# A change to a kernel

A Trainium2 kernel in raw Bass. Each change is traced through the code before it is run; then its result is given, and at the end why.

## The inputs

From the reference program:

~~~python
kernel_name = 'mk_prb_d1_jaxref_r4_f24f47'
~~~

The reference program's inputs, by name, type and shape:

~~~text
L0_attn_x: float32 [16, 1024, 256]
L0_attn_w_qkv: float32 [768, 256]
L0_attn_b_qkv: float32 [768]
L0_attn_w_out: float32 [256, 256]
L0_attn_b_out: float32 [256]
L0_ffn_base_w: float32 [256, 256]
L0_ffn_base_b: float32 [256]
L0_ffn_lora_A: float32 [256, 8]
L0_ffn_lora_B: float32 [8, 8, 256]
L0_ffn_router_w: float32 [8, 256]
L0_ffn_router_b: float32 [8]
~~~

## The kernel

This version passes the check below. Parts that the changes do not touch are left out, as marked.

~~~python
from contextlib import ExitStack
import concourse.bass as bass
from concourse import mybir
B, T, D, H, DH = 16, 1024, 256, 16, 16
E, R = 8, 8
SCALING = 2.0
EPS = 1e-5
SCORE_SCALE = DH ** -0.5
P = 128
BLK = T // P
KD = D // P
HALF = T // 2
QH = 4
QUADS = H // QH
VC = DH + 1
NML = R + E
PARTS = 3
STACK = 6 * DH
MROWS = STACK + PARTS
Q_PART = (0, 0, 1, 0, 1, 2)
K_PART = (0, 1, 0, 2, 1, 0)
MASKED = -1e30
REGIONS = []
PV_UNITS = []
for _half in range(2):
    for _kind, _j in [("A", j) for j in range(4 * _half + 1)] + [("B", 4 * _half + 1), ("C", 4 * _half + 2)]:
        _n = 1 if _kind == "C" else 2
        PV_UNITS.append((_half, _kind, _j, list(range(len(REGIONS), len(REGIONS) + _n))))
        REGIONS += [(_kind, _half, _j, 2 * a) for a in range(_n)]
NREG = len(REGIONS)
SLOTS = NREG * QUADS
MASK_REGIONS = [r for r, (kind, half, j, _) in enumerate(REGIONS) if j >= 4 * half]
EXP_RING, MAX_RING, PT_RING, LAG = 3, 3, 12, 3
PV_AT = [(u[3][-1] + LAG) % NREG for u in PV_UNITS]
HALF_END = [max(u[3][-1] for u in PV_UNITS if u[0] == h) for h in range(2)]
MAX_BANKS = []
for _i in range(BLK):
    _c0 = min(_i + 1, 4) * P
    _n = min(QH, HALF // _c0)
    MAX_BANKS += [(_i, 0, 0, _c0, list(range(a, a + _n))) for a in range(0, QH, _n)]
    if _i >= 4:
        _c1 = (_i - 3) * P
        _n = min(QH, HALF // _c1)
        MAX_BANKS += [(_i, 1, HALF, _c1, list(range(a, a + _n))) for a in range(0, QH, _n)]
NMAX = len(MAX_BANKS)
MT_SLOT = 13
assert 2 * NREG % PT_RING == 0 and 2 * NREG % EXP_RING == 0
UNIT = ((18, 21), (27, 28), (34, 35), (41, 42))
T_AT = (5, 8, 10, 12)
TASKS = sorted(
    [(2, "stack3", 3)]
    + [(s, "load_ln", c) for c, s in enumerate((0, 0, 5, 8))] + [(s, "stats", c) for c, s in enumerate((2, 4, 7, 9))]
    + [(s, "norm", c) for c, s in enumerate((4, 7, 9, 11))] + [(s, "T", c) for c, s in enumerate(T_AT)]
    + [(14 + c, "O", c) for c in range(4)] + [(15 + c, "store", c) for c in range(4)] + [(28, "load_x", 0)]
    + [(UNIT[u // 2][u % 2], "QK", u) for u in range(8)]
    + [(e, "rotated", u) for u, (_, e) in enumerate(UNIT)] + [(e + 2, "part0", u) for u, (_, e) in enumerate(UNIT)]
    + [(e + 2, "left0", u) for u, (_, e) in enumerate(UNIT)] + [(e + 4, "part1", u) for u, (_, e) in enumerate(UNIT)]
    + [(e + 4, "left1", u) for u, (_, e) in enumerate(UNIT)] + [(e + 5, "write", u) for u, (_, e) in enumerate(UNIT)]
    + [(s, "V", i) for i, s in enumerate((23, 26, 32, 33, 39, 50, 51, 52))]
    + [(48, "stack", 0), (50, "stack", 1), (58, "stack", 2)]
    + [(53, "gate_logits", 0), (54, "gate_exp", 0), (56, "gates", 0), (58, "GT", 0)] + [(49 + 2 * c, "bias", c) for c in range(4)]
    + [(s, "F", c) for c, s in enumerate((60, 63, 68, 69))]
)
LOAD = {"O": (0.9, 0.7), "stats": (0.0, 1.0), "norm": (0.0, 0.5), "T": (0.9, 0.0), "QK": (1.8, 1.4), "V": (1.0, 0.6),
        "gates": (0.0, 1.2), "gate_logits": (0.0, 0.3), "GT": (0.9, 0.0), "F": (2.6, 0.7)}
PV_LOAD = {"A": 1.8, "B": 1.9, "C": 1.0}
MAX_WINDOWS = [(0, 13), (13, 31), (31, 49), (53, 67)]
def spread_max():
    load = [[0.5, 0.9 if s % NREG == 6 else 0.0] for s in range(SLOTS)]
    for s, k, _ in TASKS:
        for n in range(2):
            load[s][n] += LOAD.get(k, (0.0, 0.0))[n]
    for g in range(QUADS):
        for _, k, _, regions in PV_UNITS:
            load[g * NREG + (regions[-1] + LAG) % NREG][0] += PV_LOAD[k]
    table = [(s // NREG, range(0)) for s in range(SLOTS)]
    for g, (start, end) in enumerate(MAX_WINDOWS):
        count = [0] * SLOTS
        for _ in range(NMAX):
            s = min(range(start, end), key=lambda n: (max(load[n][0] + 0.28, load[n][1] + 0.62) - max(load[n]), max(load[n])))
            count[s] += 1
            load[s][0] += 0.28
            load[s][1] += 0.62
        for s in range(start, end):
            table[s] = (g, range(sum(count[:s]), sum(count[:s + 1])))
    return table
MAX_AT = spread_max()
BANK_KINDS = ("O", "T", "QK", "V", "GT", "F", "MT")
MTS = [(18 * g + MT_SLOT, "MT", g) for g in range(QUADS)]
BANK_ORDER = [(k, i) for s, k, i in sorted(TASKS + MTS, key=lambda x: (x[0], x[1] == "MT")) if k in BANK_KINDS]
NBANK = len(BANK_ORDER)
PERIOD0_ORDER = [x for x in BANK_ORDER if x[0] != "O"]
LAST_ORDER = [x for x in BANK_ORDER if x[0] == "O" or x in [("MT", g) for g in range(QUADS - 1)]]
FIRST_ORDER = [("T", c) for c in range(4)] + [("QK", u) for u in range(8)] + [("V", i) for i in range(BLK)]
FIRST_ORDER += [("GT", 0)] + [("F", c) for c in range(4)] + [("MT", -1)]
NFIRST = len(FIRST_ORDER)
END_BASE = NFIRST - 4 + NBANK * (B - 1) + len(LAST_ORDER)
def attention_ffn_block(nc, x_in, wqk_in, bqk_in, wv_in, bv_in, base_in, wout_in, lora_in, bo_in, bb_in, cos_in, sin_in, out):
    f32, bf16 = mybir.dt.float32, mybir.dt.bfloat16
    ALU, ACT, AX = mybir.AluOpType, mybir.ActivationFunctionType, mybir.AxisListType.X
    x_blocks = x_in.rearrange("b (n p) d -> b p n d", p=P)
    out_blocks = out.rearrange("b (n p) d -> b p n d", p=P)
    parts_dram = [nc.dram_tensor(f"parts{n}_dram", (2, PARTS, P, 2, T), bf16, kind="Internal").ap() for n in range(2)]
    rsum_dram = nc.dram_tensor("rsum_dram", (QH, T), f32, kind="Internal").ap()
    with ExitStack() as ctx:
        def sb(name, shape, dt=f32):
            return ctx.enter_context(nc.sbuf_tensor(name, shape, dt))
        def sem(name):
            return ctx.enter_context(nc.semaphore(name))
# ... lines 110 to 155 left out
        exp_ps = [ctx.enter_context(nc.psum_tensor(f"exp_ps{n}", [P, HALF], f32)) for n in range(EXP_RING)]
        max_ps = [ctx.enter_context(nc.psum_tensor(f"max_ps{n}", [P, HALF], f32)) for n in range(MAX_RING)]
        pv_ps = ctx.enter_context(nc.psum_tensor("pv_ps", [P, HALF], f32))
        misc = ctx.enter_context(nc.psum_tensor("misc", [P, HALF], f32))
# ... lines 160 to 187 left out
        exped = sem("exped")
# ... lines 189 to 199 left out
        NHALF = 2 * NREG
        DIAG = 2 * len(MASK_REGIONS)
        def misc_count(b, kind, idx):
            if b is None:
                return FIRST_ORDER.index((kind, idx))
            if is_zero(b):
                return NFIRST + PERIOD0_ORDER.index((kind, idx))
            order = LAST_ORDER if isinstance(b, int) and b == B - 1 else BANK_ORDER
            return NFIRST - 4 + NBANK * b + order.index((kind, idx))
        def misc_of(bb_, kind, idx):
            return misc_count(None, kind, idx) if isinstance(bb_, int) and bb_ == 0 else misc_count(bb_ - 1, kind, idx)
        def is_zero(v):
            return isinstance(v, int) and v == 0
        def wait_alone(eng, semaphore, count):
            if not isinstance(count, int):
                count = eng.to_reg(count)
            eng.wait_ge(ident_ready, 1)
            eng.wait_ge(semaphore, count)
        def run_periods(eng, first, period, end):
            first()
            period(0, 0)
            with eng.Fori(0, (B - 2) // 2) as i:
                period(i * 2 + 1, 1)
                period(i * 2 + 2, 0)
            period(B - 1, 1)
            end()
        def tasks_at(b, s):
            for slot, kind, idx in TASKS:
                if slot == s:
                    if kind in ("O", "store") and is_zero(b):
                        continue
                    if kind not in ("O", "store", "stack3") and isinstance(b, int) and b == B - 1:
                        continue
                    yield kind, idx
        def has_next(b, g):
            return not (isinstance(b, int) and b == B - 1 and g == QUADS - 1)
        def next_quad(b, g):
            return (b, g + 1) if g < QUADS - 1 else (b + 1, 0)
        def max_before_misc(b, s):
            return 2 + (s % NREG in PV_AT) + any(k in ("O", "QK", "F") for k, _ in tasks_at(b, s))
        def max_banks(b, s):
            return MAX_AT[s][1] if has_next(b, MAX_AT[s][0]) else range(0)
        @block.sync
        def _(sp):
            def load_x(bn, par):
                if not is_zero(bn) and not (isinstance(bn, int) and bn == 1):
                    wait_alone(sp, stored, 64 * (bn - 1))
                sp.dma_start(x[par][:], x_blocks[bn]).then_inc(x_landed[par], 16)
            def load_ln(bn, c):
                if not (is_zero(bn) and c < 2):
                    wait_alone(sp, xn_ready, bn * 4 + c - 1)
                sp.dma_start(x_ln[c % 2][:], x_blocks[bn][:, 2 * c:2 * c + 2, :]).then_inc(ln_landed[c % 2], 16)
            def store(n, bp, par, c):
                wait_alone(sp, misc_drained, n + 1)
                sp.dma_start(out_blocks[bp][:, 2 * c:2 * c + 2, :], x[par][:, 2 * c:2 * c + 2, :]).then_inc(stored, 16)
            def write_parts(bn, par, u):
                qk, half = u // 2, u % 2
                wait_alone(sp, rot_steps, bn * 16 + u * 4 + 4)
                dst = parts_dram[par][qk].rearrange("p q e t -> q p e t")[:, :, :, half * HALF:(half + 1) * HALF]
                for n in range(PARTS):
                    sp.dma_start(dst[:, n], parts[:, n]).then_inc(parts_landed, 16)
            def load_stack(bn, par, g):
                wait_alone(sp, parts_landed, (bn + 1) * 16 * 4 * PARTS)
                if not is_zero(bn):
                    wait_alone(sp, scored, bn * (2 * SLOTS) - 2 * SLOTS + NHALF * (g + 1))
                for st, qk, order in ((qs[g], 0, Q_PART), (ks[g], 1, K_PART)):
                    for c, part in enumerate(order):
                        src = parts_dram[par][qk, part].rearrange("(h d) e t -> h (d e) t", h=H)[g * QH:(g + 1) * QH]
                        sp.dma_start(st[c * DH:(c + 1) * DH, :, :], src.rearrange("h r t -> r h t")).then_inc(stack_landed[g], 16)
            def max_rows(bt, g):
                wait_alone(sp, mrow_ready, bt * QUADS + g + 1)
                for c in range(PARTS):
                    sp.dma_start(qs[g][STACK + c:STACK + c + 1, :, :], mrow[:, c, :]).then_inc(rows_landed[g], 16)
            def half_out(b, g, half):
                hh = g // 2
                if half == 0 and g % 2 == 0:
                    if not (is_zero(b) and hh == 0):
                        if not is_zero(b):
                            wait_alone(sp, misc_filled, misc_count(b, "O", 3) + 1)
                wait_alone(sp, evacuated, b * 8 + g * 2 + half + 1)
                if half == 0 and not (is_zero(b) and g == 0):
                    wait_alone(sp, recip_ready, b * QUADS + g)
                for a in range(QH):
                    row = (g % 2 * QH + a) * DH
                    sp.dma_start(oc[row:row + DH, hh, half * HALF:(half + 1) * HALF], oev[32 * a:32 * a + DH, half, :]).then_inc(halves_landed[half], 16)
                    at = a * BLK + half * (BLK // 2)
                    sp.dma_start(su[at:at + BLK // 2, :], oev[32 * a + DH:32 * a + VC, half, :]).then_inc(halves_landed[half], 16)
            def sums_out(b, g):
                q = b * QUADS + g
                wait_alone(sp, recip_ready, q + 1)
                if not (is_zero(b) and g == 0):
                    wait_alone(sp, sc_landed, q * 64)
                sp.dma_start(rsum_dram.rearrange("a (c t) -> (a c) t", t=P), su_inv[:, :]).then_inc(rsum_landed, 16)
                wait_alone(sp, rsum_landed, (q + 1) * 16)
                if g % 2 == 0 and not (is_zero(b) and g == 0):
                    wait_alone(sp, attn_ready, b * 2 + g // 2)
                for a in range(QH):
                    row = (g % 2 * QH + a) * DH
                    sp.dma_start(sc[row:row + DH, :], rsum_dram[a:a + 1, :].broadcast_to([DH, T])).then_inc(sc_landed, 16)
# ... lines 299 to 313 left out
            def period(b, par):
                for s in range(SLOTS):
                    g, r = divmod(s, NREG)
                    if g == 0 and r == 3 and not is_zero(b):
                        half_out(b - 1, QUADS - 1, 1)
                    if g == 0 and r == 7 and not is_zero(b):
                        sums_out(b - 1, QUADS - 1)
                    if g > 0 and r == 3:
                        half_out(b, g - 1, 1)
                    if g > 0 and r == 7:
                        sums_out(b, g - 1)
                    if r == 9 and g > 0:
                        half_out(b, g, 0)
                    if g == 1 and r == 1:
                        half_out(b, 0, 0)
                    for kind, idx in tasks_at(b, s):
                        if kind == "stack3":
                            load_stack(b, par, 3)
                        elif kind == "stack":
                            load_stack(b + 1, 1 - par, idx)
                        elif kind == "load_ln":
                            load_ln(b + 1, idx)
                        elif kind == "load_x" and not is_zero(b):
                            load_x(b + 1, 1 - par)
                        elif kind == "store":
                            store(misc_count(b, "O", idx), b - 1, 1 - par, idx)
                        elif kind == "write":
                            write_parts(b + 1, 1 - par, idx)
                    if r == MT_SLOT and has_next(b, g):
                        if g < QUADS - 1:
                            max_rows(b, g + 1)
                        else:
                            max_rows(b + 1, 0)
            def end():
                half_out(B - 1, QUADS - 1, 1)
                sums_out(B - 1, QUADS - 1)
                for c in range(4):
                    store(END_BASE + c, B - 1, 1, c)
                wait_alone(sp, stored, 64 * B)
                wait_alone(sp, rsum_landed, 16 * QUADS * B)
                wait_alone(sp, parts_landed, 16 * 4 * PARTS * B)
            run_periods(sp, first, period, end)
        @block.tensor
        def _(pe):
            def bank_free(n):
                if not is_zero(n):
                    pe.wait_ge(misc_drained, n)
            def nothing():
                pass
            def transposes(bn, c):
                bank_free(misc_of(bn, "T", c))
                pe.wait_ge(xn_ready, bn * 4 + c + 1)
                for k in range(KD):
                    for m in range(2):
                        last = nc.tensor.transpose(misc[:, k * 256 + m * P:k * 256 + (m + 1) * P], xn[c % 2][:, m, k * P:(k + 1) * P], identf[:])
                last.then_inc(misc_filled, 1)
            def project_qk(bn, u, between=nothing):
                bank_free(misc_of(bn, "QK", u))
                tile_, half = 2 * (u // 4) + u % 2, u // 2 % 2
                for k in range(KD):
                    last = nc.tensor.matmul(misc[:, :], wqk[:, k, tile_, :], xnT[:, k, half * HALF:(half + 1) * HALF], start=(k == 0), stop=(k == KD - 1))
                    if k == 0:
                        between()
                last.then_inc(misc_filled, 1)
            def project_v(bn, i):
                bank_free(misc_of(bn, "V", i))
                for k in range(KD):
                    last = nc.tensor.matmul(misc[:, 0:D + NML], xnT[:, k, i * P:(i + 1) * P], wv[:, k, :], start=(k == 0), stop=(k == KD - 1))
                last.then_inc(misc_filled, 1)
            def transpose_gates(bn):
                bank_free(misc_of(bn, "GT", 0))
                pe.wait_ge(gate_steps, bn * 6 + 6)
                for c in range(BLK // 2):
                    last = nc.tensor.transpose(misc[:, c * P:(c + 1) * P], gm[:, 2 * c:2 * c + 2, :, :].rearrange("p n e r -> p (n e r)"), identf[:])
                last.then_inc(misc_filled, 1)
            def ffn(bn, c, between=nothing):
                bank_free(misc_of(bn, "F", c))
                for m in range(2):
                    dst, i = misc[:, m * D:(m + 1) * D], 2 * c + m
                    for k in range(KD):
                        nc.tensor.matmul(dst, xnT[:, k, i * P:(i + 1) * P], base[:, k, :], start=(k == 0), stop=False)
                    last = nc.tensor.matmul(dst, gmT[:, c, :], lora[:, m, :], start=False, stop=True)
                    if m == 0:
                        between()
                last.then_inc(misc_filled, 1)
            def out_product(n, bp, c, between=nothing):
                bank_free(n)
                if c == 0:
                    pe.wait_ge(attn_ready, bp * 2 + 2)
                for m in range(2):
                    i = 2 * c + m
                    for k in range(KD):
                        last = nc.tensor.matmul(misc[:, m * D:(m + 1) * D], oc[:, k, i * P:(i + 1) * P], wout[:, k, :], start=(k == 0), stop=(k == KD - 1))
                    if m == 0:
                        between()
                last.then_inc(misc_filled, 1)
            def transpose_max(n, q):
                bank_free(n)
                pe.wait_ge(rmax_ready, q + 1)
                nc.tensor.transpose(misc[0:QH * BLK, 0:P], rmax[:].rearrange("p h i -> p (h i)"), identf[:]).then_inc(misc_filled, 1)
            def max_bank(bt, g, m):
                i, _, key0, w, heads = MAX_BANKS[m]
                q = bt * QUADS + g
                if m == 0:
                    pe.wait_ge(stack_landed[g], (bt + 1) * 192)
                if not (is_zero(q) and m < MAX_RING):
                    before = m - MAX_RING if m >= MAX_RING else max(n for n in range(NMAX) if n % MAX_RING == m) - NMAX
                    pe.wait_ge(max_reduced, q * NMAX + before + 1)
                bank = max_ps[m % MAX_RING]
                diag = key0 + w == (i + 1) * P
                for n, h in enumerate(heads):
                    last = nc.tensor.matmul(bank[:, n * w:(n + 1) * w], qs[g][0:STACK, h, i * P:(i + 1) * P], ks[g][0:STACK, h, key0:key0 + w], start=True, stop=not diag)
                    if diag:
                        last = nc.tensor.matmul(bank[:, (n + 1) * w - P:(n + 1) * w], identb[:], maskb[:], start=False, stop=True)
                last.then_inc(max_scored, 1)
            def score_bank(b, g, r, a):
                at_quad = 2 * r + a
                n = b * (2 * SLOTS) + g * NHALF + at_quad
                kind, half, j, h0 = REGIONS[r]
                t0 = half * HALF
                if at_quad == 0:
                    pe.wait_ge(rows_landed[g], (b + 1) * 48)
                if not (isinstance(n, int) and n < EXP_RING):
                    pe.wait_ge(exped, n - EXP_RING + 1)
                ps = exp_ps[at_quad % EXP_RING]
                if kind == "A":
                    todo = [(0, h0 + a, j, 0)]
                elif kind == "B":
                    todo = [(0, h0 + a, j, P), (3 * P, h0 + a, j + 2, 3 * P)]
                else:
                    todo = [(h * 2 * P, 2 * a + h, j, 2 * P) for h in range(2)]
                for at, h, jj, f in todo:
                    w = HALF - f
                    last = nc.tensor.matmul(ps[:, at:at + w], ks[g][0:MROWS, h, jj * P:(jj + 1) * P], qs[g][0:MROWS, h, t0 + f:t0 + HALF], start=True, stop=True)
                last.then_inc(scored, 1)
            def pv_unit(b, par, g, unit):
                half, kind, j, regions = unit
                q0 = b * (2 * SLOTS) + g * NHALF
                if regions[0] == 0 and g == 0:
                    pe.wait_ge(v_ready, b * BLK + BLK)
                pe.wait_ge(exped, q0 + 2 * regions[-1] + 2)
                if j >= 4 * half:
                    pe.wait_ge(masked, (b * QUADS + g) * DIAG + 2 * MASK_REGIONS.index(regions[-1]) + 2)
                if j == 0 and not (is_zero(b) and g == 0 and half == 0):
                    pe.wait_ge(evacuated, (b * QUADS + g) * 2 + half)
                for h in range(QH):
                    if kind == "C":
# ... lines 461 to 470 left out
            def late_pv(b, par, s):
                g, r = divmod(s - LAG, NREG)
                for unit in PV_UNITS:
                    if unit[3][-1] == r:
                        pv_unit(b, par, g, unit)
            def first():
                pe.wait_ge(ident_ready, 1)
                pe.wait_ge(weights_landed, 16 * 11)
                for c in range(4):
                    transposes(0, c)
                for u in range(8):
                    project_qk(0, u)
                for i in range(BLK):
                    project_v(0, i)
                transpose_gates(0)
                for c in range(4):
                    ffn(0, c)
                pe.wait_ge(consts_ready, 1)
                for m in range(NMAX):
                    max_bank(0, 0, m)
                transpose_max(misc_count(None, "MT", -1), 0)
            def period(b, par):
                for s in range(SLOTS):
                    g, r = divmod(s, NREG)
                    banks = iter(max_banks(b, s))
                    def one_max():
                        for m in banks:
                            max_bank(*next_quad(b, MAX_AT[s][0]), m)
                            return
                    for a in range(2):
                        score_bank(b, g, r, a)
                        one_max()
                    if s >= LAG:
                        late_pv(b, par, s)
                    elif not is_zero(b):
                        late_pv(b - 1, 1 - par, s + SLOTS)
                    if r in PV_AT:
                        one_max()
                    for kind, idx in tasks_at(b, s):
                        if kind == "O":
                            out_product(misc_count(b, "O", idx), b - 1, idx, one_max)
                        elif kind == "T":
                            transposes(b + 1, idx)
                        elif kind == "QK":
                            project_qk(b + 1, idx, one_max)
                        elif kind == "V":
                            project_v(b + 1, idx)
                        elif kind == "GT":
                            transpose_gates(b + 1)
                        elif kind == "F":
                            ffn(b + 1, idx, one_max)
                    for m in banks:
                        max_bank(*next_quad(b, MAX_AT[s][0]), m)
                    if r == MT_SLOT and has_next(b, g):
                        transpose_max(misc_count(b, "MT", g), b * QUADS + g + 1)
            def end():
                for s in range(LAG):
                    late_pv(B - 1, 1, SLOTS + s)
                for c in range(4):
                    out_product(END_BASE + c, B - 1, c)
            run_periods(pe, first, period, end)
        @block.scalar
        def _(act):
            def drain_misc(dst, n):
                act.wait_ge(misc_filled, n + 1)
                nc.scalar.activation(dst, misc[:, :] if len(dst.shape) == 2 else misc[:, :].rearrange("p (a n) -> p a n", a=dst.shape[1]), ACT.Copy).then_inc(misc_drained, 1)
            def transposed_rows(bn, c):
                drain_misc(xnT[:, :, c * 256:(c + 1) * 256], misc_of(bn, "T", c))
            def transposed_gates(bn):
                drain_misc(gmT[:, :, :], misc_of(bn, "GT", 0))
            def part(bn, u, n):
                if n == 0 and not (is_zero(bn) and u == 0):
                    act.wait_ge(parts_landed, (bn * 4 + u) * 16 * PARTS)
                act.wait_ge(rot_steps, bn * 16 + u * 4 + (2 if n == 0 else 3))
                nc.scalar.activation(parts[:, n, :, :], rot[:, 2 * n:2 * n + 2, :], ACT.Copy).then_inc(cast_steps, 1)
            def gate_exps(bn):
                act.wait_ge(gate_steps, bn * 6 + 2)
                nc.scalar.activation(gexp[:], glog[:], ACT.Exp).then_inc(gate_exp, 1)
            def exp_bank(b, g, r, a):
                at_quad = 2 * r + a
                n = b * (2 * SLOTS) + g * NHALF + at_quad
                act.wait_ge(scored, n + 1)
                if not (isinstance(n, int) and n < PT_RING):
                    act.wait_ge(pv_done, n - PT_RING + 1)
                nc.scalar.activation(pt[at_quad % PT_RING][:], exp_ps[at_quad % EXP_RING][:], ACT.Exp, scale=SCORE_SCALE).then_inc(exped, 1)
            def evacuate(b, g, half):
                act.wait_ge(pv_done, b * (2 * SLOTS) + g * NHALF + 2 * HALF_END[half] + 2)
                if not (is_zero(b) and g == 0):
                    act.wait_ge(halves_landed[half], (b * QUADS + g) * 128)
                nc.scalar.activation(oev[:, half, :], pv_ps[:, :], ACT.Copy).then_inc(evacuated, 1)
            def first():
                for c in range(4):
                    transposed_rows(0, c)
                for u in range(4):
                    part(0, u, 0)
                    part(0, u, 1)
                gate_exps(0)
                transposed_gates(0)
            def period(b, par):
                for s in range(SLOTS):
                    g, r = divmod(s, NREG)
                    for a in range(2):
                        exp_bank(b, g, r, a)
                    if r == LAG + HALF_END[0] + 1:
                        evacuate(b, g, 0)
                    if r == LAG:
                        if g > 0:
                            evacuate(b, g - 1, 1)
                        elif not is_zero(b):
                            evacuate(b - 1, QUADS - 1, 1)
                    for kind, idx in tasks_at(b, s):
                        if kind == "T":
                            transposed_rows(b + 1, idx)
                        elif kind == "GT":
                            transposed_gates(b + 1)
                        elif kind == "part0":
                            part(b + 1, idx, 0)
                        elif kind == "part1":
                            part(b + 1, idx, 1)
                        elif kind == "gate_exp":
                            gate_exps(b + 1)
            def end():
                evacuate(B - 1, QUADS - 1, 1)
            run_periods(act, first, period, end)
        @block.vector
        def _(dve):
            def statistics(bn, c):
                dve.wait_ge(ln_landed[c % 2], bn * 32 + (c // 2) * 16 + 16)
                for m in range(2):
                    last = nc.vector.bn_stats(bst[:, 2 * c + m, :], x_ln[c % 2][:, m, :])
                last.then_inc(stat_steps, 1)
                wait_alone(dve, stat_steps, bn * 4 + c + 1)
                for i in (2 * c, 2 * c + 1):
                    last = nc.vector.bn_aggr(mv[:, i, :], bst[:, i, :])
                last.then_inc(mv_ready, 1)
            def normalise(bn, c):
                dve.wait_ge(rstd_steps, bn * 8 + c * 2 + 2)
                if not (is_zero(bn) and c < 2):
                    n = misc_of(bn, "T", c - 2) if c >= 2 else misc_of(bn - 1, "F", 3)
                    dve.wait_ge(misc_filled, n + 1)
                for m in range(2):
                    i = 2 * c + m
                    last = nc.vector.tensor_scalar(xn[c % 2][:, m, :], x_ln[c % 2][:, m, :], mv[:, i, 0:1], rstd[:, i:i + 1], ALU.subtract, ALU.mult)
                last.then_inc(xn_ready, 1)
            def rotate(bn, u):
                unit, eo, half, tile_ = u // 2, u % 2, u // 2 % 2, 2 * (u // 4) + u % 2
                dve.wait_ge(misc_filled, misc_of(bn, "QK", u) + 1)
                if eo == 0 and not (is_zero(bn) and unit == 0):
                    dve.wait_ge(rot_steps, bn * 16 + unit * 4)
                cols = slice(half * HALF, (half + 1) * HALF)
                for dst, table, at_end in ((0 + eo, (cos, sin)[eo], False), (2 + eo, (sin, cos)[eo], True)):
                    last = nc.vector.scalar_tensor_tensor(rot[:, dst, :], misc[:, :], bqk[:, tile_:tile_ + 1], table[:, cols], ALU.add, ALU.mult)
                    if not at_end:
                        last.then_inc(rot_in, 1)
                last.then_inc(misc_drained, 1)
            def values(bn, par, i):
                dve.wait_ge(misc_filled, misc_of(bn, "V", i) + 1)
                if i == 0 and not is_zero(bn) and not (isinstance(bn, int) and bn == 1):
                    dve.wait_ge(pv_done, bn * (2 * SLOTS) - 2 * SLOTS)
                nc.vector.tensor_tensor(v_aug[par][:, i, :, 0:DH], misc[:, 0:D].rearrange("p (h d) -> p h d", d=DH),
                                        bv[:, 0:D].rearrange("p (h d) -> p h d", d=DH), ALU.add).then_inc(v_ready, 1)
                nc.vector.tensor_tensor(ml[:, i, :], misc[:, D:D + NML], bv[:, D:D + NML], ALU.add).then_inc(misc_drained, 1)
            def gate_logits(bn):
                dve.wait_ge(misc_drained, misc_of(bn, "V", BLK - 1) + 1)
                logits = ml[:, :, R:NML]
                nc.vector.tensor_reduce(gmax[:], logits, AX, ALU.max).then_inc(gate_steps, 1)
                dve.wait_ge(gate_steps, bn * 6 + 1)
                nc.vector.tensor_tensor(glog[:], logits, gmax[:].unsqueeze(2).broadcast_to([P, BLK, E]), ALU.subtract).then_inc(gate_steps, 1)
            def gates(bn):
                dve.wait_ge(gate_exp, bn + 1)
                nc.vector.tensor_reduce(gsum[:], gexp[:], AX, ALU.add).then_inc(gate_steps, 1)
                dve.wait_ge(gate_steps, bn * 6 + 3)
                nc.vector.reciprocal(gmax[:], gsum[:]).then_inc(gate_steps, 1)
                dve.wait_ge(gate_steps, bn * 6 + 4)
                nc.vector.tensor_tensor(gate[:], gexp[:], gmax[:].unsqueeze(2).broadcast_to([P, BLK, E]), ALU.mult).then_inc(gate_steps, 1)
                dve.wait_ge(gate_steps, bn * 6 + 5)
                for i in range(BLK):
                    last = nc.vector.scalar_tensor_tensor(gm[:, i], gate[:, i].unsqueeze(2).broadcast_to([P, E, R]), SCALING,
                                                          ml[:, i, 0:R].unsqueeze(1).broadcast_to([P, E, R]), ALU.mult, ALU.mult)
                last.then_inc(gate_steps, 1)
            def add_ffn(bn, par, c):
                dve.wait_ge(misc_filled, misc_of(bn, "F", c) + 1)
                dve.wait_ge(xb_ready, bn * 4 + c + 1)
                rows = x[par][:, 2 * c:2 * c + 2, :]
                nc.vector.tensor_tensor(rows, misc[:, :].rearrange("p (n d) -> p n d", n=2), rows, ALU.add).then_inc(misc_drained, 1)
            def add_attention(n, bp, par, c):
                dve.wait_ge(misc_filled, n + 1)
                rows = x[par][:, 2 * c:2 * c + 2, :]
                nc.vector.tensor_tensor(rows, misc[:, :].rearrange("p (n d) -> p n d", n=2), rows, ALU.add).then_inc(misc_drained, 1)
            def reduce_bank(bt, g, m):
                i, c, _, w, heads = MAX_BANKS[m]
                q = bt * QUADS + g
                dve.wait_ge(max_scored, q * NMAX + m + 1)
                if m == 0 and not is_zero(q):
                    dve.wait_ge(rmax_ready, q)
                nc.vector.tensor_reduce(pmax[:, heads[0]:heads[-1] + 1, i, c], max_ps[m % MAX_RING][:, 0:len(heads) * w].rearrange("p (h w) -> p h w", w=w),
                                        AX, ALU.max).then_inc(max_reduced, 1)
            def row_max(bt, g):
                q = bt * QUADS + g
                dve.wait_ge(max_reduced, (q + 1) * NMAX)
                nc.vector.tensor_tensor(rmax[:], pmax[:, :, :, 0], pmax[:, :, :, 1], ALU.max).then_inc(rmax_ready, 1)
            def max_parts(n, bt, g):
                q = bt * QUADS + g
                dve.wait_ge(misc_filled, n + 1)
                if not is_zero(q):
                    dve.wait_ge(rows_landed[(g - 1) % QUADS], (bt + 1) * 48 if g > 0 else bt * 48)
                neg = misc[0:QH * BLK, 0:P]
                nc.vector.tensor_scalar(mrow[:, 0, :], neg, -1.0, None, ALU.mult).then_inc(quad_steps, 1)
                dve.wait_ge(quad_steps, q * 2 + 1)
                nc.vector.scalar_tensor_tensor(mres[:], neg, -1.0, mrow[:, 0, :], ALU.mult, ALU.subtract).then_inc(misc_drained, 1)
                dve.wait_ge(misc_drained, n + 1)
                nc.vector.tensor_copy(mrow[:, 1, :], mres[:]).then_inc(quad_steps, 1)
                dve.wait_ge(quad_steps, q * 2 + 2)
                nc.vector.tensor_tensor(mrow[:, 2, :], mres[:], mrow[:, 1, :], ALU.subtract).then_inc(mrow_ready, 1)
            def invert_sums(b, g):
                q = b * QUADS + g
                for half in range(2):
                    dve.wait_ge(halves_landed[half], (q + 1) * 128)
                if not (is_zero(b) and g == 0):
                    dve.wait_ge(rsum_landed, q * 16)
                nc.vector.reciprocal(su_inv[:], su[:]).then_inc(recip_ready, 1)
            def first():
# ... lines 693 to 698 left out
                last.then_inc(consts_ready, 1)
                dve.wait_ge(weights_landed, 16 * 11)
                for c in range(4):
                    statistics(0, c)
                    normalise(0, c)
                for u in range(8):
                    rotate(0, u)
                for i in range(BLK):
                    values(0, 0, i)
                gate_logits(0)
                gates(0)
                for c in range(4):
                    add_ffn(0, 0, c)
                for m in range(NMAX):
                    reduce_bank(0, 0, m)
                row_max(0, 0)
                max_parts(misc_count(None, "MT", -1), 0, 0)
            def period(b, par):
                for s in range(SLOTS):
                    g, r = divmod(s, NREG)
                    banks = max_banks(b, s)
                    first_banks = max_before_misc(b, s)
                    for m in banks[:first_banks]:
                        reduce_bank(*next_quad(b, MAX_AT[s][0]), m)
                    for kind, idx in tasks_at(b, s):
                        if kind == "O":
                            add_attention(misc_count(b, "O", idx), b - 1, 1 - par, idx)
                        elif kind == "stats":
                            statistics(b + 1, idx)
                        elif kind == "norm":
                            normalise(b + 1, idx)
                        elif kind == "QK":
                            rotate(b + 1, idx)
                        elif kind == "V":
                            values(b + 1, 1 - par, idx)
                        elif kind == "gate_logits":
                            gate_logits(b + 1)
                        elif kind == "gates":
                            gates(b + 1)
                        elif kind == "F":
                            add_ffn(b + 1, 1 - par, idx)
                    for m in banks[first_banks:]:
                        reduce_bank(*next_quad(b, MAX_AT[s][0]), m)
                    if banks and banks[-1] == NMAX - 1:
                        row_max(*next_quad(b, MAX_AT[s][0]))
                    if r == 6:
                        if g > 0:
                            invert_sums(b, g - 1)
                        elif not is_zero(b):
                            invert_sums(b - 1, QUADS - 1)
                    if r == MT_SLOT and has_next(b, g):
                        max_parts(misc_count(b, "MT", g), *next_quad(b, g))
            def end():
                invert_sums(B - 1, QUADS - 1)
                for c in range(4):
                    add_attention(END_BASE + c, B - 1, 1, c)
            run_periods(dve, first, period, end)
        @block.gpsimd
        def _(pool):
            def inverse_deviation(bn, c):
                blocks = slice(2 * c, 2 * c + 2)
                wait_alone(pool, mv_ready, bn * 4 + c + 1)
                nc.gpsimd.tensor_scalar(veps[:, blocks], mv[:, blocks, 1], EPS, None, ALU.add).then_inc(rstd_steps, 1)
                pool.wait_ge(rstd_steps, bn * 8 + c * 2 + 1)
                nc.gpsimd.tensor_tensor(rstd[:, blocks], veps[:, blocks], minus_half[:, blocks], ALU.pow).then_inc(rstd_steps, 1)
            def add_biases(bn, par, c):
                pool.wait_ge(x_landed[par], bn * 8 + (8 if par else 16))
                for i in (2 * c, 2 * c + 1):
                    last = nc.gpsimd.tensor_tensor(x[par][:, i, :], x[par][:, i, :], bo[:], ALU.add)
                last.then_inc(xb_ready, 1)
            def rotated(bn, u):
                pool.wait_ge(rot_in, bn * 8 + u * 2 + 2)
                pool.wait_ge(misc_drained, misc_of(bn, "QK", 2 * u + 1) + 1)
                nc.gpsimd.tensor_tensor(rot[:, 0, :], rot[:, 0, :], rot[:, 1, :], ALU.subtract).then_inc(rot_steps, 1)
                pool.wait_ge(rot_steps, bn * 16 + u * 4 + 1)
                nc.gpsimd.tensor_tensor(rot[:, 1, :], rot[:, 2, :], rot[:, 3, :], ALU.add).then_inc(rot_steps, 1)
                pool.wait_ge(rot_steps, bn * 16 + u * 4 + 2)
            def left_over(bn, u, n):
                pool.wait_ge(cast_steps, bn * 8 + u * 2 + n + 1)
                for e in range(2):
                    dst = rot[:, 2 + e, :] if n == 0 else parts[:, 2, e, :]
                    last = nc.gpsimd.tensor_tensor(dst, rot[:, 2 * n + e, :], parts[:, n, e, :], ALU.subtract)
                last.then_inc(rot_steps, 1)
            def mask_bank(b, g, r, a):
                wait_alone(pool, exped, b * (2 * SLOTS) + g * NHALF + 2 * r + a + 1)
                tile_ = pt[(2 * r + a) % PT_RING]
                if REGIONS[r][0] == "A":
                    n, blocks = 1, tile_[:, 0:P]
                elif REGIONS[r][0] == "B":
                    n, blocks = 2, tile_[:, :].rearrange("p (c t) -> p c t", t=P)[:, 0:4:3, :]
                else:
                    n, blocks = 2, tile_[:, :].rearrange("p (h w) -> p h w", h=2)[:, :, 0:P]
                nc.gpsimd.affine_select(out=blocks, in_=blocks, compare_op=ALU.is_ge, fill=0.0, base=0, pattern=[[0, n], [1, P]],
                                        channel_multiplier=-1).then_inc(masked, 1)
            def scale_heads(b, hh):
                pool.wait_ge(sc_landed, (b * QUADS + 2 * hh + 2) * 64)
                for n in range(2):
                    for half in range(2):
                        pool.wait_ge(halves_landed[half], (b * QUADS + 2 * hh + 2) * 128)
                    cols = slice(n * HALF, (n + 1) * HALF)
                    last = nc.gpsimd.tensor_tensor(oc[:, hh, cols], oc[:, hh, cols], sc[:, cols], ALU.mult)
                last.then_inc(attn_ready, 1)
# ... lines 801 to 821 left out
            def period(b, par):
                for s in range(SLOTS):
                    g, r = divmod(s, NREG)
                    if r in MASK_REGIONS:
                        for a in range(2):
                            mask_bank(b, g, r, a)
                    if r == 10 and g == 2:
                        scale_heads(b, 0)
                    if r == 10 and g == 0 and not is_zero(b):
                        scale_heads(b - 1, 1)
                    for kind, idx in tasks_at(b, s):
                        if kind == "stats":
                            inverse_deviation(b + 1, idx)
                        elif kind == "bias":
                            add_biases(b + 1, 1 - par, idx)
                        elif kind == "rotated":
                            rotated(b + 1, idx)
                        elif kind == "left0":
                            left_over(b + 1, idx, 0)
                        elif kind == "left1":
                            left_over(b + 1, idx, 1)
            def end():
                scale_heads(B - 1, 1)
            run_periods(pool, first, period, end)
_INS = ["x_in", "wqk_in", "bqk_in", "wv_in", "bv_in", "base_in", "wout_in", "lora_in", "bo_in", "bb_in", "cos_in", "sin_in"]
def kernel(**inputs):
# ... lines 848 to 850 left out
    def rows_of(a):
        return a.reshape(KD, P, -1).transpose(1, 0, 2)
# ... lines 853 to 857 left out
    angle = np.tile(inv_freq, H)[:, None] * np.arange(T, dtype=np.float32)[None, :]
# ... lines 859 to 877 left out
    for name in _INS:
        a = np.ascontiguousarray(arrays[name])
        given[f"{name}_dram"] = a
        args.append(nc.dram_tensor(f"{name}_dram", a.shape, mybir.dt.from_np(a.dtype), kind="ExternalInput").ap())
    args.append(nc.dram_tensor("out_dram", (B, T, D), mybir.dt.float32, kind="ExternalOutput").ap())
# ... lines 883 to 886 left out
~~~

## The check

Each version is built for the chip and then run in the instruction-level simulator with its race detector on. The run must end, and the outputs must be finite and agree with the reference within bounds. A version can fail by a data race, a semaphore race, a deadlock, NaN or inf, wrong values, a read of memory that it has not written, or a refusal by the build. The simulator fills memory that was never written with NaN and refuses most reads of bytes that still belong to an earlier tile.

## Change 1, to the kernel above

~~~diff
--- before.py
+++ after.py
@@ -43,7 +43,6 @@
         _n = min(QH, HALF // _c1)
         MAX_BANKS += [(_i, 1, HALF, _c1, list(range(a, a + _n))) for a in range(0, QH, _n)]
 NMAX = len(MAX_BANKS)
-MT_SLOT = 13
 assert 2 * NREG % PT_RING == 0 and 2 * NREG % EXP_RING == 0
 UNIT = ((18, 21), (27, 28), (34, 35), (41, 42))
 T_AT = (5, 8, 10, 12)
@@ -61,32 +60,74 @@
     + [(53, "gate_logits", 0), (54, "gate_exp", 0), (56, "gates", 0), (58, "GT", 0)] + [(49 + 2 * c, "bias", c) for c in range(4)]
     + [(s, "F", c) for c, s in enumerate((60, 63, 68, 69))]
 )
-LOAD = {"O": (0.9, 0.7), "stats": (0.0, 1.0), "norm": (0.0, 0.5), "T": (0.9, 0.0), "QK": (1.8, 1.4), "V": (1.0, 0.6),
-        "gates": (0.0, 1.2), "gate_logits": (0.0, 0.3), "GT": (0.9, 0.0), "F": (2.6, 0.7)}
-PV_LOAD = {"A": 1.8, "B": 1.9, "C": 1.0}
-MAX_WINDOWS = [(0, 13), (13, 31), (31, 49), (53, 67)]
-def spread_max():
-    load = [[0.5, 0.9 if s % NREG == 6 else 0.0] for s in range(SLOTS)]
-    for s, k, _ in TASKS:
-        for n in range(2):
-            load[s][n] += LOAD.get(k, (0.0, 0.0))[n]
-    for g in range(QUADS):
-        for _, k, _, regions in PV_UNITS:
-            load[g * NREG + (regions[-1] + LAG) % NREG][0] += PV_LOAD[k]
-    table = [(s // NREG, range(0)) for s in range(SLOTS)]
-    for g, (start, end) in enumerate(MAX_WINDOWS):
-        count = [0] * SLOTS
-        for _ in range(NMAX):
-            s = min(range(start, end), key=lambda n: (max(load[n][0] + 0.28, load[n][1] + 0.62) - max(load[n]), max(load[n])))
-            count[s] += 1
-            load[s][0] += 0.28
-            load[s][1] += 0.62
-        for s in range(start, end):
-            table[s] = (g, range(sum(count[:s]), sum(count[:s + 1])))
-    return table
-MAX_AT = spread_max()
+PE_TIME = {"O": (0.86, 0.86), "T": (0.86,), "QK": (0.88, 0.88), "V": (0.93,), "GT": (0.86,), "F": (1.3, 1.3)}
+DVE_TIME = {"O": 0.6, "stats": 0.82, "norm": 0.64, "QK": 1.32, "V": 0.42, "gate_logits": 0.3, "gates": 1.6, "F": 0.6}
+ACT_TIME = {"T": 0.48, "GT": 0.48, "part0": 0.95, "part1": 0.95}
+PV_TIME = {"A": 0.88, "B": 0.9, "C": 0.45}
+SCORE_TIME, EXP_TIME, RECIP_TIME, SIGNAL_TIME = 0.23, 0.48, 0.87, 0.12
+POINTS = 5
+MAX_START = (0, 12, 12, 53)
+MAX_END = (13, 31, 49, 67)
+def bank_time(m):
+    i, _, key0, w, heads = MAX_BANKS[m]
+    return len(heads) * (w / 2400 + 0.06 * (key0 + w == (i + 1) * P)) + 0.01, len(heads) * w / 960 + 0.07
+def plan_max():
+    table = [(0, [[] for _ in range(POINTS)]) for _ in range(SLOTS)]
+    close = []
+    pe = act = dve = 0.0
+    free = [0.0] * MAX_RING
+    exped = [0.0] * (EXP_RING + 1)
+    g = m = 0
+    for s in range(SLOTS):
+        r = s % NREG
+        placed = [[] for _ in range(POINTS)]
+        slot_g = g
+        def point(n, force=False):
+            nonlocal pe, dve, m
+            if slot_g != g or g >= QUADS or s < MAX_START[g]:
+                return
+            limit = 1 if n < 3 or n == 3 else 3
+            while m < NMAX and (force or (len(placed[n]) < limit and free[m % MAX_RING] + SIGNAL_TIME <= pe + SLACK)):
+                t_pe, t_dve = bank_time(m)
+                pe = max(pe, free[m % MAX_RING] + SIGNAL_TIME) + t_pe
+                dve = max(dve, pe + SIGNAL_TIME) + t_dve
+                free[m % MAX_RING] = dve
+                placed[n].append(m)
+                m += 1
+        for a in range(2):
+            pe = max(pe, exped[-EXP_RING] + SIGNAL_TIME) + SCORE_TIME
+            act = max(act, pe + SIGNAL_TIME) + EXP_TIME
+            exped.append(act)
+            point(a)
+        for _, kind, _, regions in PV_UNITS:
+            if (regions[-1] + LAG) % NREG == r:
+                pe += PV_TIME[kind]
+                point(2)
+        tasks = [k for slot, k, _ in TASKS if slot == s]
+        big = [k for k in tasks if k in PE_TIME]
+        for k in big:
+            pieces = PE_TIME[k]
+            for n, t in enumerate(pieces):
+                pe += t
+                if n + 1 < len(pieces):
+                    point(3)
+        for k in tasks:
+            if k in DVE_TIME:
+                dve = max(dve, pe + SIGNAL_TIME if k in big else 0.0) + DVE_TIME[k]
+            if k in ACT_TIME:
+                act = max(act, pe + SIGNAL_TIME if k in big else 0.0) + ACT_TIME[k]
+        if r == 6:
+            dve += RECIP_TIME
+        point(4, force=g < QUADS and s == MAX_END[g] - 1)
+        table[s] = (slot_g, placed)
+        if m == NMAX:
+            close.append(s + 1)
+            g, m = g + 1, 0
+    return table, close
+SLACK = 0.3
+MAX_PLAN, MT_AT = plan_max()
 BANK_KINDS = ("O", "T", "QK", "V", "GT", "F", "MT")
-MTS = [(18 * g + MT_SLOT, "MT", g) for g in range(QUADS)]
+MTS = [(s, "MT", g) for g, s in enumerate(MT_AT)]
 BANK_ORDER = [(k, i) for s, k, i in sorted(TASKS + MTS, key=lambda x: (x[0], x[1] == "MT")) if k in BANK_KINDS]
 NBANK = len(BANK_ORDER)
 PERIOD0_ORDER = [x for x in BANK_ORDER if x[0] != "O"]
@@ -235,10 +276,9 @@
             return not (isinstance(b, int) and b == B - 1 and g == QUADS - 1)
         def next_quad(b, g):
             return (b, g + 1) if g < QUADS - 1 else (b + 1, 0)
-        def max_before_misc(b, s):
-            return 2 + (s % NREG in PV_AT) + any(k in ("O", "QK", "F") for k, _ in tasks_at(b, s))
-        def max_banks(b, s):
-            return MAX_AT[s][1] if has_next(b, MAX_AT[s][0]) else range(0)
+        def max_banks(b, s, points=range(POINTS)):
+            g, placed = MAX_PLAN[s]
+            return [m for n in points for m in placed[n]] if has_next(b, g) else []
         @block.sync
         def _(sp):
             def load_x(bn, par):
@@ -339,11 +379,9 @@
                             store(misc_count(b, "O", idx), b - 1, 1 - par, idx)
                         elif kind == "write":
                             write_parts(b + 1, 1 - par, idx)
-                    if r == MT_SLOT and has_next(b, g):
-                        if g < QUADS - 1:
-                            max_rows(b, g + 1)
-                        else:
-                            max_rows(b + 1, 0)
+                    for q in range(QUADS):
+                        if s == MT_AT[q] and has_next(b, q):
+                            max_rows(*next_quad(b, q))
             def end():
                 half_out(B - 1, QUADS - 1, 1)
                 sums_out(B - 1, QUADS - 1)
@@ -492,37 +530,36 @@
             def period(b, par):
                 for s in range(SLOTS):
                     g, r = divmod(s, NREG)
-                    banks = iter(max_banks(b, s))
-                    def one_max():
-                        for m in banks:
-                            max_bank(*next_quad(b, MAX_AT[s][0]), m)
-                            return
+                    def max_point(n):
+                        for m in max_banks(b, s, (n,)):
+                            max_bank(*next_quad(b, MAX_PLAN[s][0]), m)
+                    def within():
+                        max_point(3)
                     for a in range(2):
                         score_bank(b, g, r, a)
-                        one_max()
+                        max_point(a)
                     if s >= LAG:
                         late_pv(b, par, s)
                     elif not is_zero(b):
                         late_pv(b - 1, 1 - par, s + SLOTS)
-                    if r in PV_AT:
-                        one_max()
+                    max_point(2)
                     for kind, idx in tasks_at(b, s):
                         if kind == "O":
-                            out_product(misc_count(b, "O", idx), b - 1, idx, one_max)
+                            out_product(misc_count(b, "O", idx), b - 1, idx, within)
                         elif kind == "T":
                             transposes(b + 1, idx)
                         elif kind == "QK":
-                            project_qk(b + 1, idx, one_max)
+                            project_qk(b + 1, idx, within)
                         elif kind == "V":
                             project_v(b + 1, idx)
                         elif kind == "GT":
                             transpose_gates(b + 1)
                         elif kind == "F":
-                            ffn(b + 1, idx, one_max)
-                    for m in banks:
-                        max_bank(*next_quad(b, MAX_AT[s][0]), m)
-                    if r == MT_SLOT and has_next(b, g):
-                        transpose_max(misc_count(b, "MT", g), b * QUADS + g + 1)
+                            ffn(b + 1, idx, within)
+                    max_point(4)
+                    for q in range(QUADS):
+                        if s == MT_AT[q] and has_next(b, q):
+                            transpose_max(misc_count(b, "MT", q), b * QUADS + q + 1)
             def end():
                 for s in range(LAG):
                     late_pv(B - 1, 1, SLOTS + s)
@@ -716,10 +753,8 @@
             def period(b, par):
                 for s in range(SLOTS):
                     g, r = divmod(s, NREG)
-                    banks = max_banks(b, s)
-                    first_banks = max_before_misc(b, s)
-                    for m in banks[:first_banks]:
-                        reduce_bank(*next_quad(b, MAX_AT[s][0]), m)
+                    for m in max_banks(b, s, range(4)):
+                        reduce_bank(*next_quad(b, MAX_PLAN[s][0]), m)
                     for kind, idx in tasks_at(b, s):
                         if kind == "O":
                             add_attention(misc_count(b, "O", idx), b - 1, 1 - par, idx)
@@ -737,17 +772,18 @@
                             gates(b + 1)
                         elif kind == "F":
                             add_ffn(b + 1, 1 - par, idx)
-                    for m in banks[first_banks:]:
-                        reduce_bank(*next_quad(b, MAX_AT[s][0]), m)
-                    if banks and banks[-1] == NMAX - 1:
-                        row_max(*next_quad(b, MAX_AT[s][0]))
+                    for m in max_banks(b, s, (4,)):
+                        reduce_bank(*next_quad(b, MAX_PLAN[s][0]), m)
+                    if NMAX - 1 in max_banks(b, s):
+                        row_max(*next_quad(b, MAX_PLAN[s][0]))
                     if r == 6:
                         if g > 0:
                             invert_sums(b, g - 1)
                         elif not is_zero(b):
                             invert_sums(b - 1, QUADS - 1)
-                    if r == MT_SLOT and has_next(b, g):
-                        max_parts(misc_count(b, "MT", g), *next_quad(b, g))
+                    for q in range(QUADS):
+                        if s == MT_AT[q] and has_next(b, q):
+                            max_parts(misc_count(b, "MT", q), *next_quad(b, q))
             def end():
                 invert_sums(B - 1, QUADS - 1)
                 for c in range(4):
~~~

### Trace

1. Hunks, in order.
 - `MT_SLOT` removed.
 - `spread_max` becomes `plan_max`, giving `MAX_PLAN[s] = (group, five lists of banks)` and `MT_AT`. It decides the order on `max_ps`, `max_scored`, `max_reduced`.
 - `MTS` uses `MT_AT`, so `misc` order counts change.
 - `max_before_misc` goes; `max_banks` takes `points`.
 - sync: `max_rows` at `MT_AT[q]` (`mrow`, `qs` rows, `rows_landed`).
 - tensor: `max_point(0..4)`, with point 3 passed as `within` into O, QK and F; `transpose_max` at `MT_AT[q]`.
 - vector: points 0-3 are reduced before the tasks, point 4 after; `row_max` and `max_parts` follow.

2. Constants. Half 0 gives A0 (2), B (2), C (1), and half 1 gives five A (10), B (2), C (1), so NREG = 18 and SLOTS = 72. MAX_BANKS by i: 1, 2, 4, 4, 5, 6, 8, 8, so NMAX = 38. The forced `point(4, force=...)` at slots 12, 30, 48 and 66 closes each group, so `MT_AT` has four entries, at most 13, 31, 49, 67.

3. Does `plan_max` run? `SLACK` is assigned before the call; `nonlocal pe, dve, m` names locals of `plan_max`; `g` is only read in `point`. Indices stay under `POINTS = 5`. It builds.

4. Are `misc` orders consistent? The sort key `(x[0], x[1] == "MT")` puts MT after the tasks of its slot. Tensor and vector both put their MT work after the task loop. `LAST_ORDER` drops MT 3, matching `has_next(b, 3)` false at B - 1. This closes.

5. Is the stack loaded before an earlier group reads it? Group 2 computes quad 3 and its `MAX_START` is 12; `stack3` is issued at slot 2, and bank 0 waits `stack_landed[g]` at `(bt + 1) * 192`. Group 3 starts at 53, and its `stack` is at 48. Closed by that wait.

6. Is `rmax` overwritten while the transpose reads it? `max_parts` waits `misc_filled` for that transpose. The vector queue meets it in slot close + 1, before a later group's `row_max` unless one slot held all 38 banks. Unforced limits give 1+1+1+1+3 = 7 per slot, and a group starting the slot after a close is not near its forced end. Closed.

7. Does each bank of the plan get issued exactly once on the tensor queue? Points 0, 1, 2 and 4 are called unconditionally in each slot. Point 3 is called only through `within`, inside `out_product`, `project_qk` and `ffn`. O is at 14-17, QK at 18, 21, 27, 28, 34, 35, 41, 42, and F at 60, 63, 68, 69: never two in one slot, so no bank is issued twice.

8. Is it ever issued zero times? `tasks_at` has `if kind in ("O", "store") and is_zero(b): continue`. In period 0 the four O tasks are skipped, so `within` never runs in slots 14-17. In period B - 1 the QK tasks are skipped likewise. The old iterator `banks` was drained afterwards by `for m in banks`; the new lists are not. On the vector queue, `max_banks(b, s, range(4))` still includes point 3. The question is whether the plan puts banks there.

9. Is the plan nonempty at point 3 of slots 14-17? Group 0 has closed by the end of slot 12, so group 1 (MAX_START 12) is active from slot 12 or 13. At 7 banks a slot, slots 12-16 take at most 35 of 38, so it is still active at slot 17. At point 3, PE time has just grown by 0.86, the first O piece. The condition is `free[m % 3] + 0.12 <= pe + 0.3`.

 Run it with P = PE time at the end of slot 12, in the late case where the last three rings free at P+0.2, P+0.8 and P+1.4. Bank 0 follows bank 36 on ring 0.
 - Slot 13: points 0 and 1 fail (0.92 > 0.76). After the 0.88 PV, m0 fits; PE 1.80, DVE 2.52. Point 4 takes m1, m2, m3: PE 2.87, DVE 4.20.
 - Slot 14: m4 at point 0 (3.24 <= 3.40), PE 3.47; m5 at point 1 (3.85 <= 4.00), PE 4.08. The O piece brings PE to 4.94; m6 needs ring 0, freed at 4.20: 4.32 <= 5.24, placed.

 So `placed[3] = [6]` in slot 14 for this start. In general, bank m-1 was placed at `free[m-4] + 0.12` or later, so ring m-3 is free within about 0.3 µs of PE's time, plus 0.6 if an O addition lies between. Two scores and an O piece add 0.46 + 0.86. The condition therefore also holds in slots 15, 16 and 17; about four banks land at point 3.

10. Run period 0, quad 1 (q = 1). Let k be the banks omitted so far. Tensor bank m waits `max_reduced >= 38 + (m - 3) + 1 = 38 + m - 2`. Before it, tensor has issued m - k banks of the group, so `max_scored` reaches 38 + m - k. Vector's j-th reduction waits `max_scored >= 38 + j + 1`, so `max_reduced` can reach at most 38 + m - k.
 - k = 1: m - 1 >= m - 2, so it proceeds. The reduction of m6 is released by m7's increment and reads the old contents of its ring bank: stale but finite.
 - k = 2: m - 2 meets m - 2, just proceeding.
 - k = 3: m - 3 < m - 2. Tensor waits for a reduction that waits for a bank tensor has not issued. Both stop.

11. Can anything else raise these counts? `max_scored` is incremented only by `max_bank`, and `max_reduced` only by `reduce_bank`; each queue is behind its own wait. The Trainium skill says the vector queue is strict FIFO and tensor matmuls start in program order, so no later bank can slip past. With only k = 2, quad 2's bank 0 would need 2*38 - 2 + 1 = 75 while only 74 are available, so that also stops.

12. Does a race come earlier? Under the shift, vector reads ring m % 3, and tensor's bank m + 3 still waits for that reduction's count, so no overlapping write appears for k up to 2. The stale maximum would be judged only on outputs after an end that is not reached. No NaN source appears, since these rings were filled in `first`.

13. Remaining: period B - 1 has the same omission at QK slots, later than period 0. `max_rows` on sync follows `MT_AT` and waits `mrow_ready`, so it stops behind the vector queue.

14. Forecast. The certain structural fault is that point 3 banks are tied to tasks that period 0 omits, while the vector queue still expects them. With three or more omitted in slots 14-17, tensor and vector block each other during quad 1 of batch 0. Wrong maxima rank below, because the run should not end.

Verdict before the run: it deadlocks (chance of passing: 3 in 100).

### Result

The version deadlocked.

~~~text
DeadlockException: Deadlock detected!
simulate(): machine quiescent with 46 timeline(s) still parked — deadlock:
  core 0 I-10936: parked on SemWait { wait: SyncWait { sync_type: semaphore, id: 129, ant_name: Some("max_scored"), wait_mode: sem_ge_imm, wait_value: Some(92), wait_reg: None }, receive_overhead_ns: 7 }
  core 0 I-13716: parked on SemWait { wait: SyncWait { sync_type: semaphore, id: 135, ant_name: Some("exped"), wait_mode: sem_ge_imm, wait_value: Some(35), wait_reg: None }, receive_overhead_ns: 35 }
  core 0 I-183: parked on SemWait { wait: SyncWait { sync_type: semaphore, id: 138, ant_name: Some("evacuated"), wait_mode: sem_ge_imm, wait_value: Some(2), wait_reg: None }, receive_overhead_ns: 0 }
[cut]
~~~

## Trying a fix

Step 8 found it. The vector wait `max_scored` 92 is 2*38 + 15 + 1: quad 2's bank 15, not step 10's quad 1. Its 15 reductions give `max_reduced` 91; with three banks skipped, tensor's bank 18 needs 92. A repair must issue skipped point 3 banks. The message is cut.

~~~diff
--- before.py
+++ after.py
@@ -534,6 +534,8 @@
                         for m in max_banks(b, s, (n,)):
                             max_bank(*next_quad(b, MAX_PLAN[s][0]), m)
+                    inner = iter(max_banks(b, s, (3,)))
                     def within():
-                        max_point(3)
+                        for m in inner:
+                            max_bank(*next_quad(b, MAX_PLAN[s][0]), m)
                     for a in range(2):
                         score_bank(b, g, r, a)
@@ -557,4 +559,5 @@
                         elif kind == "F":
                             ffn(b + 1, idx, within)
+                    within()
                     max_point(4)
                     for q in range(QUADS):
~~~

`inner` is used up by the first `within()`, so a slot with its task issues nothing twice, and the call before `max_point(4)` issues the banks when O or QK is skipped. Each quad then makes 38 increments in bank order, in period 0 and in period B - 1. Vector still reduces points 0 to 3 before its tasks, which match. The remaining risk is the moved `MT_AT` slots: a `misc`, `rmax` or `mrow` ordering fault the deadlock hid; the printed waits appear to cover each. Chance of passing: 88 in 100.

The patched version passed the check.

The pass confirms that the omitted point 3 banks were the fault and that the moved `MT_AT` slots hide no second one under this check; the patched version was not run on a chip. The patch cures the fault: tensor issues each planned bank once and in order. It gives up no part of the change, since banks inside O, QK and F stay between the pieces. No other printed place needs mending.

## Why change 1 failed

The rule is in the code: the counts in `max_scored` and `max_reduced` assume that tensor and vector walk the same banks in the same order. The earlier kernel kept this by draining leftovers with `for m in banks`, so a task dropped by `tasks_at` only moved its bank later in the slot. A chip would hang too, since nothing else increments either semaphore.

The trace in hindsight. Step 8 decided it, and the comparison by k in step 10 holds once 76 replaces 38.

Step 10 is false in "Run period 0, quad 1 (q = 1)": group 1 computes quad 2, so tensor waits for 76 + m - 2, not 38 + m - 2. In step 11, "quad 2's bank 0 would need" 75 should be about quad 3: 3*38 - 2 + 1 = 113, against 112 available. Step 14 repeats "during quad 1".

Step 13's "it stops behind the vector queue" is likely false: sync is likely the queue parked on `evacuated` 2, in `half_out(0, 0, 1)`, behind tensor and scalar.

Step 9 rested on assumed ring times. The result bears out three omitted banks, while its "about four" stays open. The failing run stopped before period B - 1, so it did not show the omission there; the patched version ran through that period and passed.

To carry over. When a planned list of work is handed out through call sites tied to conditional tasks, check the first and last batch, where tasks are dropped: every item that the consumer queue counts must still be issued by the producer queue.
